# A change to a kernel

A Trainium2 kernel in raw Bass. Each change is traced through the code before it is run; then its result is given, and at the end why.

## The inputs

From the reference program:

~~~python
kernel_name = 'mk_gnn_resnorm_d1_gnn_r8_f7e9a5'
_drawn_inputs = setup_inputs
def setup_inputs(seed: int=0):
    np.random.seed(seed)
    _w = jnp.asarray
    def _rec_inputs():
        import jax
        import jax.numpy as jnp
        _gk = jax.random.key(seed)
        x = -0.000202 + 1 * jax.random.normal(jax.random.fold_in(_gk, 1), (12500, 64), jnp.float32)
        src = jax.random.randint(jax.random.fold_in(_gk, 2), (400000,), 0, 12500, jnp.int32)
        dst = jax.random.randint(jax.random.fold_in(_gk, 3), (400000,), 0, 12500, jnp.int32)
        _o = jnp.argsort(dst, stable=True)
        src = src[_o]
        dst = dst[_o]
        edge_attr_64 = -8.16379e-05 + 0.999858 * jax.random.normal(jax.random.fold_in(_gk, 12), (400000, 64), jnp.float32)
        edge_weight1 = jax.random.uniform(jax.random.fold_in(_gk, 13), (400000, 1), jnp.float32, 0.0, 0.999999)
        return (x, src, dst, edge_attr_64, edge_weight1)
    x, src, dst, edge_attr_64, edge_weight1 = _rec_inputs()
    def _L0_gnn_setup():
        import jax, jax.numpy as jnp
        import numpy as np
        N_SRC = 12500
        N_DST = 12500
        N_EDGES = 200000
        HID = 64
        key = jax.random.key(seed)
        ks = jax.random.split(key, 7)
        feat_src = jax.random.normal(ks[0], (N_SRC, HID), dtype=jnp.float32)
        review_feat = jax.random.normal(ks[1], (N_EDGES, HID), dtype=jnp.float32)
        edge_w = jax.random.uniform(ks[2], (N_EDGES, 1), dtype=jnp.float32)
        bound = float(np.sqrt(6.0 / (HID + HID)))
        node_w = jax.random.uniform(ks[3], (HID, HID), dtype=jnp.float32, minval=-bound, maxval=bound)
        review_w = jax.random.uniform(ks[4], (HID, HID), dtype=jnp.float32, minval=-bound, maxval=bound)
        src_idx = jax.random.randint(ks[5], (N_EDGES,), 0, N_SRC, dtype=jnp.int32)
        dst_idx = jax.random.randint(ks[6], (N_EDGES,), 0, N_DST, dtype=jnp.int32)
        return {'feat_src': feat_src, 'review_feat': review_feat, 'edge_w': edge_w, 'node_w': node_w, 'review_w': review_w, 'src_idx': src_idx, 'dst_idx': dst_idx}
    _L0_gnn_all = _L0_gnn_setup()
    _L0_gnn_in = {k: v for k, v in _L0_gnn_all.items() if k in ('node_w', 'review_w')}
    del _L0_gnn_all
    return {'x': x, 'src': src, 'dst': dst, 'edge_attr_64': edge_attr_64, 'edge_weight1': edge_weight1, 'L0_gnn_node_w': _L0_gnn_in['node_w'], 'L0_gnn_review_w': _L0_gnn_in['review_w']}
def setup_inputs(seed=0):
    import zlib
    import numpy as np
    out = dict(_drawn_inputs(seed))
    spreads = {}
    factors = {}
    for name, (base, spread) in spreads.items():
        noise = np.random.default_rng([zlib.crc32(name.encode()), seed]).standard_normal(out[name].shape)
        drawn = base * np.exp(spread * noise) if base else spread * noise
        out[name] = jnp.asarray(drawn.astype(out[name].dtype))
    for name, factor in factors.items():
        out[name] = (out[name] * factor).astype(out[name].dtype)
    return out
~~~

## The kernel

This version passes the check below. Parts that the changes do not touch are left out, as marked.

~~~python
from collections import namedtuple
from contextlib import ExitStack
import concourse.bass as bass
from concourse import mybir
ALU = mybir.AluOpType
ACT = mybir.ActivationFunctionType
F32 = mybir.dt.float32
F16 = mybir.dt.float16
BF16 = mybir.dt.bfloat16
I32 = mybir.dt.int32
U32 = mybir.dt.uint32
AX_X = mybir.AxisListType.X
P = 128
LO_BITS = 7
TILES = 25
CHUNK_SLOTS = 2
PARTS = 5
PART_BUFS = 3
WIN = 128
WIN_SHIFT = 7
GT = 18
HOT_BUFS = 3
SPAN = 7
UT = 16
SLOTS = 4
BATCH = 4
CYCLE = 16
UNITS = 116
STEPS = (2, 1, 2, 1, 2, 2, 1, 2, 1, 2)
LATE_UNITS = 4
PAD = 32
BEGUN = 2
FAR = -1000.0
LN_EPS = 1e-5
def build(nc, x, src, dst, attr, weight, node_w, review_w, out):
    NODES, F = x.shape
    EDGES = src.shape[0]
    CHUNK = P * TILES
    ALL_CHUNKS = EDGES // CHUNK
    GROUP = GT * P
    UNIT = UT * P
    COUNTED_FROM = UNITS * UNIT
    COUNTED = (EDGES - COUNTED_FROM) // P
    GROUPS = (COUNTED - 1) // GT + 1
    GT0 = COUNTED - (GROUPS - 1) * GT
    PER_PART = TILES // PARTS
    NS = GT * SPAN
    HI = (NODES - 1) // P + 1
    HALF = HI * SPAN // 2
    ROUND_GROUPS = len(STEPS)
    ROUNDS = (GROUPS - 1) // ROUND_GROUPS - 1
    BT = BATCH * UT
    BATCHES = UNITS // BATCH
    QUADS = P // PAD
    BLOCKS_U = UT // QUADS
    assert EDGES == ALL_CHUNKS * CHUNK and 2 * F == P
    assert sum(STEPS) == CYCLE and CYCLE == 4 * BATCH and SLOTS == BATCH and UNITS % BATCH == 0
    assert GROUPS - 1 == (ROUNDS + 1) * ROUND_GROUPS and UNITS == (ROUNDS + 1) * CYCLE + LATE_UNITS
    assert GT0 >= HOT_BUFS and GT % HOT_BUFS == 0 and UNITS <= P and GROUPS <= P
    assert TILES == PARTS * PER_PART and WIN == 1 << WIN_SHIFT and P == 1 << LO_BITS
    assert HI % 2 == 0 and HALF <= 512 and HI * SPAN <= 2048 and NS <= P and ALL_CHUNKS <= P
    MAX_WINDOWS = (NODES - 1) // WIN + 1
    ALL_WINDOWS = MAX_WINDOWS * ALL_CHUNKS
    late_rows = range(((UNITS - LATE_UNITS) * UNIT * NODES // EDGES - WIN) // P,
                      (UNITS * UNIT * NODES // EDGES + 2 * WIN) // P + 1)
    LATE_NODES = (late_rows[0] * P, (late_rows[-1] + 1) * P)
    J = 8
# ... lines 68 to 70 left out
    BLOCKS = len(blocks)
    late = [b for b, (h, _) in enumerate(blocks) if h in late_rows]
    early = [b for b in range(BLOCKS) if b not in late]
    ACT_BLOCKS = len(early) // 2 + 1
    assert late_rows[-1] + 1 < NODES // P and late_rows[0] > 0
    BY_P = NODES // P
    G_DST_DMAS = 1 + (GT - 1) // GT0 + 1
    with ExitStack() as ctx:
        def sb(name, shape, dt=F32):
            return ctx.enter_context(nc.sbuf_tensor(name, shape, dt))
        def ps(name, shape, dt=F32):
            return ctx.enter_context(nc.psum_tensor(name, shape, dt))
        def sem(name):
            return ctx.enter_context(nc.semaphore(name))
        sums = sb("sums", [P, NODES + WIN])
        rows = sb("rows", [P, SLOTS, UT, 2 * F])
        stage = [sb(f"stage{b}", [BT, 2, P], I32) for b in range(2)]
        stage_w = [sb(f"stage_w{b}", [BT, P]) for b in range(2)]
        unit_src = sb("unit_src", [BT, P])
        unit_rel = sb("unit_rel", [BT, P])
        unit_first = sb("unit_first", [BT, 1])
        first_at = sb("first_at", [BT, 2, BATCH * BLOCKS_U])
        first_mask = sb("first_mask", [BT, 2, BATCH * BLOCKS_U])
        quad_of = sb("quad_of", [BT, P])
        all_ones = sb("all_ones", [BT, P])
        part_i = sb("part_i", [P, 2], I32)
        part_f = sb("part_f", [P, 3])
        src_cols = sb("src_cols", [P, BATCH, BT], I32)
        rel_cols = sb("rel_cols", [P, BATCH, 2, BT])
        slot_dst = sb("slot_dst", [P, BATCH, BATCH * BLOCKS_U])
        unit_hot = [sb(f"unit_hot{b}", [P, UT, PAD]) for b in range(2)]
        slot_hot = [sb(f"slot_hot{b}", [P, BLOCKS_U, WIN]) for b in range(2)]
        unit_slots = [sb(f"unit_slots{b}", [P, BLOCKS_U * 2 * F]) for b in range(2)]
        x_tab = sb("x_tab", [P, HI, F])
        counts = sb("counts", [P, HI, NS])
        g_idx = sb("g_idx", [GT, 2, P], I32)
        g_w = sb("g_w", [GT, P])
        g_attr = sb("g_attr", [P, GT, F])
        hi_lo = sb("hi_lo", [GT, 2, P], I32)
# ... lines 110 to 125 left out
        column = sb("column", [P, WIN])
# ... lines 127 to 132 left out
        room = counts[:, :, :].rearrange("p h n -> p (h n)")
        def part(at, np_, shape, dt=F32):
            size = 1
            for n in shape:
                size *= n
            flat = room[0:np_, at:at + size]
            flat = flat.bitcast(dt) if dt != F32 else flat
            return at + size, flat.rearrange("p (a b) -> p a b", a=shape[0])
        at, g_dst = part(0, GROUPS, [GT, P], I32)
        at, g_lo_hi = part(at, GROUPS, [2, GT])
        at, g_wide = part(at, GROUPS, [2, GT])
        at, g_bad = part(at, GROUPS, [1, 8])
        at, u_dst = part(at, UNITS, [UT, P], I32)
        at, u_lo_hi = part(at, UNITS, [2, UT])
        at, u_wide = part(at, UNITS, [2, UT])
        at, u_bad = part(at, UNITS, [1, 8])
        at, u_last = part(at, UNITS, [1, 1])
        at, slot_far = part(at, NS, [2, GT])
        at, bad_row = part(at, 1, [1, GROUPS + UNITS])
        at, u_rows = part(at, 1, [2, UNITS])
        at, g_worst = part(at, 1, [1, 2])
        at, calm = part(at, 1, [4, LATE_UNITS])
# ... lines 155 to 157 left out
        at, dst_i = part(0, ALL_CHUNKS, [1, CHUNK], I32)
        at, ones = part(at, P, [1, P])
        at, lo_diag = part(at, ALL_CHUNKS, [1, ALL_CHUNKS])
        at, lo_hi_col = part(at, ALL_CHUNKS, [1, 2])
        at, lo_hi_row = part(at, 1, [2, ALL_CHUNKS])
        at, windows_i = part(at, 1, [2, ALL_CHUNKS], I32)
        at, windows_f = part(at, 1, [2, ALL_CHUNKS])
        at, lo_all = part(at, P, [1, ALL_CHUNKS])
        at, base_tab = part(at, 1, [1, ALL_CHUNKS], I32)
        at, window_tab = part(at, 1, [1, ALL_CHUNKS + 1], I32)
        at, src_sb = part(at, P, [CHUNK_SLOTS, TILES], I32)
        at, dst_sb = part(at, P, [CHUNK_SLOTS, TILES], I32)
        at, w_sb = part(at, P, [CHUNK_SLOTS, TILES])
        at, dst_left = part(at, P, [1, TILES])
        at, scatter = part(at, P, [PART_BUFS, PER_PART * WIN])
        assert at <= HI * NS
        w_both = sb("w_both", [F, 2 * F])
        w_t = sb("w_t", [2 * F, 2 * F])
        w_mean = sb("w_mean", [2 * F, 1])
        x_total = sb("x_total", [P, HI])
        size = 2 * J * F
        square = room[:, 0:size].rearrange("p (b j f) -> p b j f", b=2, j=J)
        var, std, rstd = (room[:, size + n * HI:size + (n + 1) * HI] for n in range(3))
        unit_ps = ps("unit_ps", [P, BLOCKS_U * 2 * F])
        count_ps = [ps(f"count_ps{b}", [P, 2, 512]) for b in range(2)]
        x_sums_ps = ps("x_sums_ps", [P, 512])
        attr_ps = ps("attr_ps", [P, 512])
        turn_ps = ps("turn_ps", [P, 512])
        table_ps, row_ps, w_t_ps = count_ps[0][:, 0, :], count_ps[0][:, 1, :], count_ps[1][:, 1, :]
        out_ps = [count_ps[b][:, :, :].rearrange("p a (j f) -> p (a j) f", f=2 * F) for b in range(2)]
        slot_rows_ps = x_sums_ps[0:NS, P:P + 2 * F]
        slot_window_ps = turn_ps[:, 256:256 + WIN]
        unit_window_ps = turn_ps[:, 384:384 + WIN]
        batch_ps = attr_ps[:, P:P + 3 * BT]
        first_ps = attr_ps[:, P + 3 * BT:P + 3 * BT + BATCH * BLOCKS_U]
        window_ps = unit_ps
        REL_COL = (W0 + 1) * GT
        g_dst_loaded = sem("g_dst_loaded")
        u_dst_loaded = sem("u_dst_loaded")
        w_loaded = sem("w_loaded")
        x_tab_loaded = sem("x_tab_loaded")
        pool_made = sem("pool_made")
# ... lines 200 to 216 left out
        unit_hot_made = sem("unit_hot_made")
        slot_hot_made = sem("slot_hot_made")
        unit_summed = sem("unit_summed")
        unit_copied = sem("unit_copied")
# ... lines 221 to 265 left out
        def by_partition(dram, c):
            return dram[bass.ds(c * CHUNK, CHUNK)].rearrange("(p k) -> p k", k=TILES)
        def tiles_of(g):
            return GT0 if isinstance(g, int) and g == 0 else GT
        def edges_of(g):
            if isinstance(g, int) and g == 0:
                return bass.ds(COUNTED_FROM, GT0 * P)
            return bass.ds(COUNTED_FROM + GT0 * P + (g - 1) * GROUP, GROUP)
        def tiles_before(g):
            return 0 if isinstance(g, int) and g == 0 else (g - 1) * GT + GT0
        weights = weight.rearrange("e a -> (e a)")
        def is_narrow(eng):
            return eng.value_load(flag_tab[0:1, 0:1], min_val=0, max_val=1)
        def is_calm(eng):
            return eng.value_load(flag_tab[0:1, 1:2], min_val=0, max_val=1)
# ... lines 281 to 283 left out
        def unit_at(r, i):
            return Unit(r * CYCLE + i, i % CYCLE, r * BATCH + i // BATCH)
        def batch_at(r, c):
            return Batch(r * BATCH + c, c % BATCH, c % 2, r * (BATCH // 2) + c // 2)
        def round_steps(r):
            i, adds = 0, r * (CYCLE + ROUND_GROUPS) + 1
            for n, size in enumerate(STEPS):
                units = [unit_at(r, k) for k in range(i, i + size)]
                begun = [k // BATCH for k in range(i, i + size) if k % BATCH == 0]
                batch = batch_at(r, begun[0] + 2) if begun else None
                if isinstance(r, int) and batch and batch.q >= BATCHES:
                    batch = None
                yield Step(r * ROUND_GROUPS + n + 1, units, batch, adds)
                i += size
                adds += size + 1
        last_units = [unit_at(ROUNDS + 1, i) for i in range(LATE_UNITS)]
        last_adds = (ROUNDS + 1) * (CYCLE + ROUND_GROUPS) + 1
        def each_unit(eng, do):
            with eng.Fori(0, ROUNDS + 1) as r:
                for i in range(CYCLE):
                    do(unit_at(r, i))
            for unit in last_units:
                do(unit)
        def at_chunk_slot(c):
            return c, c % CHUNK_SLOTS, c // CHUNK_SLOTS
        def each_chunk(eng, do):
            with eng.Fori(0, ALL_CHUNKS // CHUNK_SLOTS) as r:
                for s in range(CHUNK_SLOTS):
                    do(r * CHUNK_SLOTS + s, s, r)
            assert ALL_CHUNKS % CHUNK_SLOTS == 1
            return do(*at_chunk_slot(ALL_CHUNKS - 1))
        @block.sync
        def _(sp):
            def load_batch(batch):
                if not isinstance(batch.q, int) or batch.q >= 2:
                    sp.wait_ge(batch_turned, batch.q - 1)
                edges = bass.ds(batch.q * (BT * P), BT * P)
                for n, dram in enumerate((src, dst)):
                    sp.dma_start(stage[batch.stage][:, n, :], dram[edges].rearrange("(t e) -> t e", e=P)
                                 ).then_inc(batch_landed[batch.stage], 16)
                sp.dma_start(stage_w[batch.stage][:, :], weights[edges].rearrange("(t e) -> t e", e=P)
                             ).then_inc(batch_landed[batch.stage], 16)
            def load_attr(unit):
                s = unit.i % SLOTS
                if not isinstance(unit.u, int) or unit.u >= SLOTS:
                    sp.wait_ge(unit_summed, unit.u - SLOTS + 1 + BEGUN)
                sp.dma_start(rows[:, s, :, F:2 * F],
                             attr[bass.ds(unit.u * UNIT, UNIT), :].rearrange("(t e) f -> e t f", e=P)
                             ).then_inc(attr_landed[s], 16)
            def load_unit(unit):
                if unit.i % BATCH == 0:
                    c = unit.i // BATCH
                    batch = Batch(unit.b + 1, (c + 1) % BATCH, (c + 1) % 2, None)
                    if not isinstance(unit.b, int) or 2 <= batch.q < BATCHES:
                        load_batch(batch)
                load_attr(unit)
            def load_chunk(c, s, r):
                sp.wait_ge(slot_free[s], r + 1)
                sp.dma_start(src_sb[:, s, :], by_partition(src, c)).then_inc(src_landed[s], 16)
                sp.dma_start(dst_sb[:, s, :], by_partition(dst, c)).then_inc(edge_landed[s], 16)
                sp.dma_start(w_sb[:, s, :], by_partition(weights, c)).then_inc(edge_landed[s], 16)
                sp.dma_start(chunk_rows[:, s, :, F:2 * F],
                             attr[bass.ds(c * CHUNK, CHUNK), :].rearrange("(p k) f -> p k f", k=TILES)
                             ).then_inc(edge_landed[s], 16)
            for c in range(2):
                load_batch(batch_at(0, c))
            sp.dma_start(u_dst, dst[0:COUNTED_FROM].rearrange("(u t e) -> u t e", t=UT, e=P)).then_inc(u_dst_loaded, 16)
            sp.dma_start(g_dst[1:GROUPS, :, :], dst[COUNTED_FROM + GT0 * P:EDGES].rearrange(
                "(g t e) -> g t e", t=GT, e=P)).then_inc(g_dst_loaded, 16)
# ... lines 353 to 369 left out
            with sp.Else():
                for s in range(SLOTS):
                    sp.wait_ge(attr_landed[s], 16)
                    sp.wait_ge(gathered[s], 16 * UT)
                sp.dma_start(dst_i[:, 0, :], dst.rearrange("(c e) -> c e", e=CHUNK)).then_inc(chunk_dst_loaded, 16)
                each_chunk(sp, load_chunk)
# ... lines 376 to 389 left out
        def _(pool):
            def gather_unit(unit):
                s, c = unit.i % SLOTS, unit.i // BATCH
                pool.wait_ge(src_ready, unit.b + 1)
                if not isinstance(unit.u, int) or unit.u >= SLOTS:
                    pool.wait_ge(unit_summed, unit.u - SLOTS + 1 + BEGUN)
                pool.sem_inc(gathers_begun, 1)
                for t in range(UT):
                    k = unit.i % BATCH * UT + t
                    pool.indirect_dma_start(
                        out=rows[:, s, t, 0:F], out_offset=None, in_=x,
                        in_offset=bass.IndirectOffsetOnAxis(ap=src_cols[:, c, k:k + 1].bitcast(U32), axis=0),
                    ).then_inc(gathered[s], 16)
            def gather_chunk(c, s, r):
                pool.wait_ge(src_landed[s], (r + 1) * 16)
                pool.wait_ge(slot_free[s], r + 1)
                pool.sem_inc(gathers_begun, 1)
                for k in range(TILES):
                    pool.indirect_dma_start(
                        out=chunk_rows[:, s, k, 0:F], out_offset=None, in_=x,
                        in_offset=bass.IndirectOffsetOnAxis(ap=src_sb[:, s, k:k + 1].bitcast(U32), axis=0),
                    ).then_inc(chunk_gathered[s][k // PER_PART], 16)
            pool.memset(ident[:, :], 0.0).then_inc(masks_made, 1)
            pool.memset(first_mask[:, 0, :], 1.0).then_inc(masks_made, 1)
            pool.memset(first_mask[:, 1, :], 0.0).then_inc(masks_made, 1)
            pool.iota(quad_of[:, :], pattern=[[1, QUADS], [0, PAD]], base=0, channel_multiplier=0,
                      allow_small_or_imprecise_dtypes=True).then_inc(masks_made, 1)
            pool.iota(part_i[:, 0:1], pattern=[[0, 1]], base=0, channel_multiplier=1).then_inc(masks_made, 1)
            pool.iota(column[:, :], pattern=[[1, WIN]], base=0, channel_multiplier=0,
                      allow_small_or_imprecise_dtypes=True).then_inc(masks_made, 1)
            pool.wait_ge(masks_made, 6)
            pool.affine_select(out=ident[:, :], in_=ident[:, :], compare_op=ALU.not_equal, fill=1.0,
                               base=0, pattern=[[-1, P]], channel_multiplier=1).then_inc(masks_made, 1)
            pool.affine_select(out=first_mask[:, 0, :], in_=first_mask[:, 0, :], compare_op=ALU.is_ge, fill=0.0,
                               base=0, pattern=[[-QUADS, BATCH * BLOCKS_U]], channel_multiplier=1
                               ).then_inc(masks_made, 1)
            pool.affine_select(out=first_mask[:, 1, :].rearrange("p (u b) -> p u b", u=BATCH),
                               in_=first_mask[:, 1, :].rearrange("p (u b) -> p u b", u=BATCH),
                               compare_op=ALU.not_equal, fill=-1.0,
                               base=0, pattern=[[-UT, BATCH], [0, BLOCKS_U]], channel_multiplier=1
                               ).then_inc(masks_made, 1)
            pool.wait_ge(masks_made, 9)
            pool.affine_select(out=first_mask[:, 0, :], in_=first_mask[:, 0, :], compare_op=ALU.is_ge, fill=0.0,
                               base=QUADS - 1, pattern=[[QUADS, BATCH * BLOCKS_U]], channel_multiplier=-1
                               ).then_inc(masks_made, 1)
            pool.memset(spread[:, :], 1.0).then_inc(pool_made, 1)
            pool.memset(fold[:, :], 0.0).then_inc(pool_made, 1)
            pool.iota(count16[:, :], pattern=[[1, HI * SPAN]], base=0, channel_multiplier=0,
                      allow_small_or_imprecise_dtypes=True).then_inc(pool_made, 1)
            pool.iota(slot_far[:, 0, :], pattern=[[-SPAN, GT]], base=0, channel_multiplier=1,
                      allow_small_or_imprecise_dtypes=True).then_inc(pool_made, 1)
            pool.wait_ge(pool_made, 4)
            pool.affine_select(out=fold[:, :], in_=fold[:, :], compare_op=ALU.not_equal, fill=1.0,
                               base=0, pattern=[[-1, F]], channel_multiplier=1).then_inc(pool_made, 1)
            pool.affine_select(out=spread[:, :], in_=spread[:, :], compare_op=ALU.is_ge, fill=0.0,
                               base=0, pattern=[[1, NS]], channel_multiplier=-SPAN).then_inc(pool_made, 1)
            pool.wait_ge(pool_made, 6)
            pool.affine_select(out=fold[:, :], in_=fold[:, :], compare_op=ALU.not_equal, fill=1.0,
                               base=-F, pattern=[[-1, F]], channel_multiplier=1).then_inc(pool_made, 1)
            pool.affine_select(out=spread[:, :], in_=spread[:, :], compare_op=ALU.is_ge, fill=0.0,
                               base=SPAN - 1, pattern=[[-1, NS]], channel_multiplier=SPAN).then_inc(pool_made, 1)
            for i in range(SLOTS):
                gather_unit(unit_at(0, i))
# ... lines 453 to 461 left out
            with pool.Else():
                for s in range(SLOTS):
                    pool.wait_ge(attr_landed[s], 16)
                    pool.wait_ge(gathered[s], 16 * UT)
                each_chunk(pool, gather_chunk)
            for n, b in enumerate((early + late)[ACT_BLOCKS:]):
# ... lines 468 to 473 left out
        def _(dve):
            steps = 0
            def step(ins):
                nonlocal steps
                steps += 1
                ins.then_inc(dve_step, 1)
                dve.wait_ge(dve_step, steps)
            def prepare_batch(batch):
                dve.wait_ge(batch_landed[batch.stage], (batch.k + 1) * 48)
                if not isinstance(batch.q, int) or batch.q >= 1:
                    dve.wait_ge(batch_turned, batch.q)
                src_i, dst_i = stage[batch.stage][:, 0, :], stage[batch.stage][:, 1, :]
                dve.tensor_reduce(unit_first[:, :], dst_i, AX_X, ALU.min).then_inc(batch_step, 1)
                dve.tensor_copy(unit_src[:, :], src_i)
                dve.wait_ge(batch_step, batch.q + 1)
                dve.tensor_scalar(unit_rel[:, :], dst_i, unit_first[:, 0:1], None, ALU.subtract)
                dve.tensor_scalar(first_at[:, :, :], first_mask[:, :, :], unit_first[:, 0:1], None, ALU.mult
                                  ).then_inc(batch_prepared, 1)
            def take_src(batch):
                dve.wait_ge(batch_read, batch.q + 1)
                dve.tensor_copy(src_cols[:, batch.buf, :], batch_ps[:, 0:BT]).then_inc(src_ready, 1)
            def make_unit_hot(unit):
                h, k = unit.i % 2, unit.i % BATCH * UT
                dve.wait_ge(batch_read, unit.b + 1)
                dve.wait_ge(unit_summed, unit.u - 1 + BEGUN)
                hot = unit_hot[h][:, :, 0:SPAN]
                rel, w = (rel_cols[:, unit.i // BATCH, n, k:k + UT].unsqueeze(2).to_broadcast([P, UT, SPAN])
                          for n in range(2))
                dve.tensor_tensor(hot, column[:, 0:SPAN].unsqueeze(1).to_broadcast([P, UT, SPAN]), rel, ALU.is_equal
                                  ).then_inc(unit_hot_made, 1)
                dve.wait_ge(unit_hot_made, unit.u * 2 + 1)
                dve.tensor_tensor(hot, hot, w, ALU.mult).then_inc(unit_hot_made, 1)
            def make_slot_hot(unit):
                k = unit.i % BATCH * BLOCKS_U
                dve.wait_ge(batch_read, unit.b + 1)
                dve.wait_ge(unit_multiplied, unit.u - 1 + BEGUN)
                dve.tensor_tensor(slot_hot[unit.i % 2][:, :, :],
                                  column[:, :].unsqueeze(1).to_broadcast([P, BLOCKS_U, WIN]),
                                  slot_dst[:, unit.i // BATCH, k:k + BLOCKS_U].unsqueeze(2).to_broadcast(
                                      [P, BLOCKS_U, WIN]), ALU.is_equal).then_inc(slot_hot_made, 1)
            def copy_unit(unit):
                dve.wait_ge(unit_summed, unit.u + 1 + BEGUN)
                dve.tensor_copy(unit_slots[unit.i % 2][:, :], unit_ps[:, :]).then_inc(unit_copied, 1)
            def add_unit(unit, before):
                base = dve.value_load(unit_tab[0:1, bass.ds(unit.u, 1)], min_val=0, max_val=NODES - 1)
                dve.wait_ge(added, before)
                dve.wait_ge(unit_multiplied, unit.u + 1 + BEGUN)
                dve.tensor_tensor(sums[:, bass.ds(base, WIN)], sums[:, bass.ds(base, WIN)], unit_window_ps, ALU.add
                                  ).then_inc(added, 1)
            def add_chunk(c, s, r, first=None):
                base = dve.value_load(base_tab[0:1, 0, bass.ds(c, 1)], min_val=0, max_val=NODES - 1)
                if first is None:
                    first = dve.value_load(window_tab[0:1, 0, bass.ds(c, 1)], min_val=0, max_val=ALL_WINDOWS)
# ... lines 527 to 531 left out
                with dve.Fori(first, until) as w:
# ... lines 533 to 549 left out
                    dve.tensor_tensor(sums[:, bass.ds(to, WIN)], sums[:, bass.ds(to, WIN)],
                                      window_ps[:, 0:WIN], ALU.add).then_inc(window_added, 1)
                dve.sem_inc(slot_free[s], 1)
                return until
# ... lines 554 to 598 left out
            def make_hot(g, tiles):
                n0 = tiles_before(g)
                for t in tiles:
                    h = t % HOT_BUFS
                    if t >= HOT_BUFS:
                        dve.wait_ge(counted, n0 + t - HOT_BUFS + 1)
                    dve.tensor_scalar(hot_key[h][:, :], count16[:, :], cols[:, KEY, t:t + 1], None, ALU.is_equal)
                    made = dve.scalar_tensor_tensor(
                        hot_lo[h][:, :, :], count16[:, 0:P].unsqueeze(1).to_broadcast([P, 3, P]), cols[:, LO, t:t + 1],
                        cols[:, W1:W0 + 1, t].unsqueeze(2).to_broadcast([P, 3, P]), ALU.is_equal, ALU.mult)
                    made.then_inc(hot_ready, 1)
# ... lines 610 to 622 left out
            def make_slots_hot(g):
                dve.wait_ge(cols_ready, g + 1)
                dve.tensor_scalar(slot_scatter[:, :], column[0:NS, :], slot_rel[:, 0:1], None, ALU.is_equal
                                  ).then_inc(slots_hot, 1)
            def add_slots(g, before):
                base = dve.value_load(group_tab[0:1, bass.ds(g, 1)], min_val=0, max_val=NODES - 1)
                dve.wait_ge(added, before)
                dve.wait_ge(slots_multiplied, g + 1)
                dve.tensor_tensor(sums[:, bass.ds(base, WIN)], sums[:, bass.ds(base, WIN)],
                                  slot_window_ps, ALU.add).then_inc(added, 1)
            def total_nodes():
                dve.wait_ge(x_tab_loaded, 32 if NODES % P else 16)
                for h0, j in blocks:
                    made = dve.tensor_reduce(x_total[:, h0:h0 + j], x_tab[:, h0:h0 + j, :], AX_X, ALU.add)
                made.then_inc(totals_ready, 1)
                dve.wait_ge(totals_ready, 1)
            def centre(b):
                h0, j = blocks[b]
                y = x_tab[:, h0:h0 + j, :]
                dve.scalar_tensor_tensor(y, x_total[:, h0:h0 + j].unsqueeze(2).to_broadcast([P, j, F]), -1.0 / F, y,
                                         ALU.mult, ALU.add).then_inc(centred, 1)
# ... lines 644 to 661 left out
                        dve.wait_ge(std_ready, before + n - 1)
                        dve.reciprocal(rstd[:, h0:h0 + j], std[:, h0:h0 + j]).then_inc(rstd_ready, 1)
            def sums_are_ready(adds):
                dve.wait_ge(added, adds)
                dve.sem_inc(sums_ready, 1)
            dve.wait_ge(masks_made, 6)
            step(dve.tensor_scalar(part_i[:, 1:2], part_i[:, 0:1], QUADS - 1, None, ALU.bitwise_and))
            step(dve.tensor_copy(part_f[:, 0:1], part_i[:, 1:2]))
            dve.tensor_scalar(quad_of[:, :], quad_of[:, :], part_f[0:BT, 0:1], None, ALU.is_equal)
            dve.memset(all_ones[:, :], 1.0)
            step(dve.tensor_scalar(part_i[:, 1:2], part_i[:, 0:1], PAD - 1, None, ALU.bitwise_and))
            step(dve.tensor_copy(part_f[:, 1:2], part_i[:, 1:2]))
            step(dve.tensor_scalar(part_f[:, 2:3], part_f[:, 1:2], float(SPAN), FAR, ALU.is_ge, ALU.mult))
            step(dve.tensor_tensor(part_f[:, 1:2], part_f[:, 1:2], part_f[:, 2:3], ALU.add))
            dve.wait_ge(masks_made, 10)
            prepare_batch(batch_at(0, 0))
            for h in range(2):
                dve.memset(unit_hot[h][:, :, :], 0.0)
            dve.memset(eps[:, :], LN_EPS)
            dve.memset(x_sums[:, :], 0.0)
# ... lines 682 to 734 left out
            step(dve.tensor_reduce(g_worst[:, 0, 0:1], bad_row[:, 0, :], AX_X, ALU.max))
            dve.tensor_scalar(flag_tab[:, 0:1], g_worst[:, 0, 0:1], 0.0, None, ALU.is_equal).then_inc(tables_ready, 1)
            dve.wait_ge(w_turned, 1)
            step(dve.tensor_reduce(w_mean[:, :], w_t_ps[:, 0:F], AX_X, ALU.add))
# ... lines 739 to 778 left out
                def run_steps(r, after):
                    steps_ = list(round_steps(r))
                    for at, next_ in zip(steps_, [*(s.units for s in steps_[1:]), after]):
                        step_of(at, next_[0:1])
# ... lines 783 to 817 left out
        def _(act):
            def load_rows(g):
                nt = tiles_of(g)
                for dram, to in ((src, g_idx[0:nt, 0, :]), (dst, g_idx[0:nt, 1, :]), (weights, g_w[0:nt, :])):
                    act.dma_start(to, dram[edges_of(g)].rearrange("(t e) -> t e", e=P)).then_inc(g_rows_landed, 16)
            def load_attr(g):
                act.dma_start(g_attr[:, 0:tiles_of(g), :], attr[edges_of(g), :].rearrange("(t e) f -> e t f", e=P)
                              ).then_inc(g_attr_landed, 16)
            def read_batch(batch):
                act.wait_ge(batch_turned, batch.q + 1)
                act.activation(slot_dst[:, batch.buf, :], first_ps, ACT.Identity, bias=part_f[:, 1:2])
                act.activation(rel_cols[:, batch.buf, :, :].rearrange("p n t -> p (n t)"), batch_ps[:, BT:3 * BT],
                               ACT.Copy).then_inc(batch_read, 1)
            def copy_unit(unit):
                act.wait_ge(unit_summed, unit.u + 1 + BEGUN)
                act.wait_ge(unit_multiplied, unit.u - 1 + BEGUN)
                act.activation(unit_slots[unit.i % 2][:, :], unit_ps[:, :], ACT.Copy).then_inc(unit_copied, 1)
            def read_cols(g):
                act.wait_ge(turned, g + 1)
                if not isinstance(g, int) or g >= 1:
                    act.wait_ge(slots_hot, g)
                nt = tiles_of(g)
                act.activation(slot_rel[0:nt * SPAN, :], turn_ps[0:nt * SPAN, REL_COL:REL_COL + 1], ACT.Identity,
                               bias=slot_no[0:nt * SPAN, 0:1])
                act.activation(cols[:, :, 0:nt], turn_ps[:, 0:REL_COL].rearrange("p (q t) -> p q t", t=GT)[:, :, 0:nt],
                               ACT.Copy).then_inc(cols_ready, 1)
            def read_slots(g):
                act.wait_ge(slots_turned, g + 1)
                act.activation(slot_rows[:, :], slot_rows_ps, ACT.Copy).then_inc(slots_read, 1)
            def read_counts(g, tiles):
                n0 = tiles_before(g)
                for t in tiles:
                    act.wait_ge(counted, n0 + t + 1)
                    if t == 0 and not (isinstance(g, int) and g == 0):
                        act.wait_ge(x_summed, g)
                    act.activation(
                        counts[:, :, t * SPAN:(t + 1) * SPAN].rearrange("p (a h) d -> p a h d", a=2),
                        count_ps[t % 2][:, :, 0:HALF].rearrange("p a (h d) -> p a h d", d=SPAN), ACT.Copy
                    ).then_inc(counts_read, 1)
            def read_attr(g):
                for odd in range(2):
                    half = slice(odd * F, (odd + 1) * F)
                    tiles = slice(odd, tiles_of(g), 2)
                    last = act.activation(attr_sums[half, :].rearrange("p (t d) -> p t d", d=SPAN)[:, tiles, :],
                                          attr_ps[half, 0:NS].rearrange("p (t d) -> p t d", d=SPAN)[:, tiles, :],
                                          ACT.Copy)
                last.then_inc(attr_read, 1)
            def read_x_sums(g):
                act.wait_ge(x_summed, g + 1)
                ns = tiles_of(g) * SPAN
                act.activation(x_sums[:, 0:ns], x_sums_ps[:, 0:ns], ACT.Copy).then_inc(x_read, 1)
            act.sem_inc(unit_copied, BEGUN)
            load_rows(0)
# ... lines 871 to 913 left out
            def square_and_root(n):
                h0, j = blocks[(early + late)[n]]
                act.wait_ge(out_added, n + 1)
                if n >= 2:
                    act.wait_ge(var_ready, n - 1)
                act.activation(square[:, n % 2, 0:j, :], x_tab[:, h0:h0 + j, :], ACT.Square).then_inc(squared, 1)
                act.wait_ge(var_ready, n + 1)
                act.activation(std[:, h0:h0 + j], var[:, h0:h0 + j], ACT.Sqrt, bias=eps[:, :], scale=1.0 / F
                               ).then_inc(std_ready, 1)
# ... lines 923 to 933 left out
        def _(pe):
            def turn_batch(batch):
                pe.wait_ge(batch_prepared, batch.q + 1)
                if not isinstance(batch.q, int) or batch.q >= 1:
                    pe.wait_ge(batch_read, batch.q)
                    pe.wait_ge(src_ready, batch.q)
                pe.matmul(first_ps, quad_of[:, :], first_at[:, 0, :], start=True, stop=False)
                pe.matmul(first_ps, all_ones[:, :], first_at[:, 1, :], start=False, stop=True)
                for n, from_ in enumerate((unit_src, unit_rel, stage_w[batch.stage])):
                    done = pe.transpose(batch_ps[:, n * BT:(n + 1) * BT], from_[:, :], ident[0:BT, 0:BT])
                done.then_inc(batch_turned, 1)
            def sum_unit(unit):
                s, h = unit.i % SLOTS, unit.i % 2
                pe.wait_ge(unit_hot_made, unit.u * 2 + 2)
                pe.wait_ge(attr_landed[s], (unit.b + 1) * 16)
                pe.wait_ge(gathered[s], (unit.b + 1) * (16 * UT))
                pe.wait_ge(unit_copied, unit.u + BEGUN)
                for b in range(BLOCKS_U):
                    for j in range(QUADS):
                        t = b * QUADS + j
                        done = pe.matmul(unit_ps[j * PAD:(j + 1) * PAD, b * 2 * F:(b + 1) * 2 * F],
                                         unit_hot[h][:, t, :], rows[:, s, t, :], start=True, stop=True)
                done.then_inc(unit_summed, 1)
            def multiply_unit(unit, before):
                pe.wait_ge(unit_copied, unit.u + 1 + BEGUN)
                pe.wait_ge(slot_hot_made, unit.u + 1)
                pe.wait_ge(added, before)
                for b in range(BLOCKS_U):
                    done = pe.matmul(unit_window_ps, unit_slots[unit.i % 2][:, b * 2 * F:(b + 1) * 2 * F],
                                     slot_hot[unit.i % 2][:, b, :], start=(b == 0), stop=(b == BLOCKS_U - 1))
                done.then_inc(unit_multiplied, 1)
            def sum_chunk(c, s, r, first=None):
                if first is None:
                    first = pe.value_load(window_tab[0:1, 0, bass.ds(c, 1)], min_val=0, max_val=ALL_WINDOWS)
                until = pe.value_load(window_tab[0:1, 0, bass.ds(c + 1, 1)], min_val=0, max_val=ALL_WINDOWS)
                with pe.Fori(first, until) as w:
                    pe.wait_ge(edge_landed[s], (r + 1) * 48)
                    pe.wait_ge(window_added, w + 1)
                    for k in range(TILES):
                        if k % PER_PART == 0:
                            pe.wait_ge(scatter_ready[k // PER_PART], w + 1)
                            pe.wait_ge(chunk_gathered[s][k // PER_PART], (r + 1) * (16 * PER_PART))
                        q, i = divmod(k, PER_PART)
                        done = pe.matmul(window_ps[:, 0:WIN], chunk_rows[:, s, k, :],
                                         scatter[:, q % PART_BUFS, i * WIN:(i + 1) * WIN],
                                         start=(k == 0), stop=(k == TILES - 1))
                        if i == PER_PART - 1 and q < PARTS - PART_BUFS:
                            done.then_inc(part_used[q], 1)
                    done.then_inc(window_summed, 1)
                return until
            def turn_cols(g):
                pe.wait_ge(prepared, g + 1)
                if not isinstance(g, int) or g >= 1:
                    pe.wait_ge(cols_ready, g)
                nt = tiles_of(g)
                pe.matmul(turn_ps[0:nt * SPAN, REL_COL:REL_COL + 1], spread[0:nt, 0:nt * SPAN], tile_first[0:nt, 0:1],
                          start=True, stop=True)
                for q in range(W0):
                    pe.transpose(turn_ps[:, q * GT:q * GT + nt], packed[0:nt, q, :], ident[0:nt, 0:nt])
                pe.transpose(turn_ps[:, W0 * GT:W0 * GT + nt], g_w[0:nt, :], ident[0:nt, 0:nt]).then_inc(turned, 1)
# ... lines 994 to 1010 left out
            def wait_attr(g):
                pe.wait_ge(g_attr_landed, (g + 1) * 16)
                if not isinstance(g, int) or g >= 1:
                    pe.wait_ge(attr_read, g)
            def sum_x(g, batch=None):
# ... lines 1016 to 1019 left out
                for hi in range(HI):
# ... lines 1021 to 1027 left out
                    done = pe.matmul(x_sums_ps[half * F:(half + 1) * F, 0:ns], x_tab[:, hi, :], counts[:, hi, 0:ns],
                                     start=(hi < 2), stop=(hi >= HI - 2))
                done.then_inc(x_summed, 1)
            def turn_slots(g):
                pe.wait_ge(x_read, g + 1)
                pe.wait_ge(attr_read, g + 1)
                pe.matmul(slot_rows_ps[:, 0:F], x_sums[:, :], fold[:, :], start=True, stop=True)
                pe.matmul(slot_rows_ps[:, F:2 * F], attr_sums[:, :], fold[:, :], start=True, stop=True
                          ).then_inc(slots_turned, 1)
            def multiply_slots(g, before):
                pe.wait_ge(added, before)
                pe.wait_ge(slots_read, g + 1)
                pe.wait_ge(slots_hot, g + 1)
                pe.matmul(slot_window_ps, slot_rows[:, :], slot_scatter[:, :], start=True, stop=True
                          ).then_inc(slots_multiplied, 1)
            def multiply_out(which, before, ready):
                pe.wait_ge(sums_ready, ready)
                for n, b in enumerate(which, before):
                    h0, j = blocks[b]
                    if n >= 2:
                        pe.wait_ge(out_added, n - 1)
                    for i in range(j):
                        last = pe.matmul(out_ps[n % 2][:, i, :], sums[:, (h0 + i) * P:(h0 + i + 1) * P], w_t[:, :],
                                         start=True, stop=True)
                    last.then_inc(out_multiplied, 1)
# ... lines 1053 to 1091 left out
                def run_steps(r):
                    batch = None
                    for at in round_steps(r):
                        step_of(at, batch)
                        batch = at.batch
# ... lines 1097 to 1111 left out
            with pe.Else():
# ... lines 1113 to 1118 left out
                pe.matmul(table_ps[:, 0:ALL_CHUNKS], ones[0:ALL_CHUNKS, 0, :], lo_diag[:, 0, :],
                          start=True, stop=True).then_inc(chunk_turned, 1)
                pe.wait_ge(chunk_tables, 1)
                each_chunk(pe, sum_chunk)
                multiply_out(early, 0, 2)
            multiply_out(late, len(early), 2)
INPUTS = ["x", "src", "dst", "edge_attr_64", "edge_weight1", "L0_gnn_node_w", "L0_gnn_review_w"]
def kernel(**inputs):
# ... lines 1127 to 1131 left out
    for name in INPUTS:
        a = np.ascontiguousarray(inputs[name])
        arrays[name] = a
        args.append(nc.dram_tensor(name, a.shape, mybir.dt.from_np(a.dtype), kind="ExternalInput").ap())
    out = nc.dram_tensor("out", arrays["x"].shape, F32, kind="ExternalOutput").ap()
# ... lines 1137 to 1140 left out
~~~

## The check

Each version is built for the chip and then run in the instruction-level simulator with its race detector on. The run must end, and the outputs must be finite and agree with the reference within bounds. A version can fail by a data race, a semaphore race, a deadlock, NaN or inf, wrong values, a read of memory that it has not written, or a refusal by the build. The simulator fills memory that was never written with NaN and refuses most reads of bytes that still belong to an earlier tile.

## Change 1, to the kernel above

~~~diff
--- before.py
+++ after.py
@@ -29,6 +29,7 @@
 STEPS = (2, 1, 2, 1, 2, 2, 1, 2, 1, 2)
 LATE_UNITS = 4
 PAD = 32
+SUB = 8
 BEGUN = 2
 FAR = -1000.0
 LN_EPS = 1e-5
@@ -52,7 +53,8 @@
     BT = BATCH * UT
     BATCHES = UNITS // BATCH
     QUADS = P // PAD
-    BLOCKS_U = UT // QUADS
+    STACK = UT // QUADS
+    assert STACK * SUB == PAD and SPAN <= SUB
     assert EDGES == ALL_CHUNKS * CHUNK and 2 * F == P
     assert sum(STEPS) == CYCLE and CYCLE == 4 * BATCH and SLOTS == BATCH and UNITS % BATCH == 0
     assert GROUPS - 1 == (ROUNDS + 1) * ROUND_GROUPS and UNITS == (ROUNDS + 1) * CYCLE + LATE_UNITS
@@ -89,18 +91,18 @@
         unit_src = sb("unit_src", [BT, P])
         unit_rel = sb("unit_rel", [BT, P])
         unit_first = sb("unit_first", [BT, 1])
-        first_at = sb("first_at", [BT, 2, BATCH * BLOCKS_U])
-        first_mask = sb("first_mask", [BT, 2, BATCH * BLOCKS_U])
+        first_at = sb("first_at", [BT, 2, BATCH])
+        first_mask = sb("first_mask", [BT, 2, BATCH])
         quad_of = sb("quad_of", [BT, P])
         all_ones = sb("all_ones", [BT, P])
         part_i = sb("part_i", [P, 2], I32)
         part_f = sb("part_f", [P, 3])
         src_cols = sb("src_cols", [P, BATCH, BT], I32)
         rel_cols = sb("rel_cols", [P, BATCH, 2, BT])
-        slot_dst = sb("slot_dst", [P, BATCH, BATCH * BLOCKS_U])
-        unit_hot = [sb(f"unit_hot{b}", [P, UT, PAD]) for b in range(2)]
-        slot_hot = [sb(f"slot_hot{b}", [P, BLOCKS_U, WIN]) for b in range(2)]
-        unit_slots = [sb(f"unit_slots{b}", [P, BLOCKS_U * 2 * F]) for b in range(2)]
+        slot_dst = sb("slot_dst", [P, BATCH, BATCH])
+        unit_hot = [sb(f"unit_hot{b}", [P, STACK, QUADS * PAD + SUB]) for b in range(2)]
+        slot_hot = [sb(f"slot_hot{b}", [P, WIN]) for b in range(2)]
+        unit_slots = [sb(f"unit_slots{b}", [P, 2 * F]) for b in range(2)]
         x_tab = sb("x_tab", [P, HI, F])
         counts = sb("counts", [P, HI, NS])
         g_idx = sb("g_idx", [GT, 2, P], I32)
@@ -178,7 +180,7 @@
         size = 2 * J * F
         square = room[:, 0:size].rearrange("p (b j f) -> p b j f", b=2, j=J)
         var, std, rstd = (room[:, size + n * HI:size + (n + 1) * HI] for n in range(3))
-        unit_ps = ps("unit_ps", [P, BLOCKS_U * 2 * F])
+        unit_ps = ps("unit_ps", [P, 512])
         count_ps = [ps(f"count_ps{b}", [P, 2, 512]) for b in range(2)]
         x_sums_ps = ps("x_sums_ps", [P, 512])
         attr_ps = ps("attr_ps", [P, 512])
@@ -189,8 +191,8 @@
         slot_window_ps = turn_ps[:, 256:256 + WIN]
         unit_window_ps = turn_ps[:, 384:384 + WIN]
         batch_ps = attr_ps[:, P:P + 3 * BT]
-        first_ps = attr_ps[:, P + 3 * BT:P + 3 * BT + BATCH * BLOCKS_U]
-        window_ps = unit_ps
+        first_ps = attr_ps[:, P + 3 * BT:P + 3 * BT + BATCH]
+        window_ps = unit_ps[:, 0:WIN]
         REL_COL = (W0 + 1) * GT
         g_dst_loaded = sem("g_dst_loaded")
         u_dst_loaded = sem("u_dst_loaded")
@@ -412,7 +414,7 @@
             pool.memset(ident[:, :], 0.0).then_inc(masks_made, 1)
             pool.memset(first_mask[:, 0, :], 1.0).then_inc(masks_made, 1)
             pool.memset(first_mask[:, 1, :], 0.0).then_inc(masks_made, 1)
-            pool.iota(quad_of[:, :], pattern=[[1, QUADS], [0, PAD]], base=0, channel_multiplier=0,
+            pool.iota(quad_of[:, :], pattern=[[1, QUADS], [QUADS, STACK], [0, SUB]], base=0, channel_multiplier=0,
                       allow_small_or_imprecise_dtypes=True).then_inc(masks_made, 1)
             pool.iota(part_i[:, 0:1], pattern=[[0, 1]], base=0, channel_multiplier=1).then_inc(masks_made, 1)
             pool.iota(column[:, :], pattern=[[1, WIN]], base=0, channel_multiplier=0,
@@ -421,16 +423,15 @@
             pool.affine_select(out=ident[:, :], in_=ident[:, :], compare_op=ALU.not_equal, fill=1.0,
                                base=0, pattern=[[-1, P]], channel_multiplier=1).then_inc(masks_made, 1)
             pool.affine_select(out=first_mask[:, 0, :], in_=first_mask[:, 0, :], compare_op=ALU.is_ge, fill=0.0,
-                               base=0, pattern=[[-QUADS, BATCH * BLOCKS_U]], channel_multiplier=1
+                               base=0, pattern=[[-UT, BATCH]], channel_multiplier=1
                                ).then_inc(masks_made, 1)
-            pool.affine_select(out=first_mask[:, 1, :].rearrange("p (u b) -> p u b", u=BATCH),
-                               in_=first_mask[:, 1, :].rearrange("p (u b) -> p u b", u=BATCH),
+            pool.affine_select(out=first_mask[:, 1, :], in_=first_mask[:, 1, :],
                                compare_op=ALU.not_equal, fill=-1.0,
-                               base=0, pattern=[[-UT, BATCH], [0, BLOCKS_U]], channel_multiplier=1
+                               base=0, pattern=[[-UT, BATCH]], channel_multiplier=1
                                ).then_inc(masks_made, 1)
             pool.wait_ge(masks_made, 9)
             pool.affine_select(out=first_mask[:, 0, :], in_=first_mask[:, 0, :], compare_op=ALU.is_ge, fill=0.0,
-                               base=QUADS - 1, pattern=[[QUADS, BATCH * BLOCKS_U]], channel_multiplier=-1
+                               base=UT - 1, pattern=[[UT, BATCH]], channel_multiplier=-1
                                ).then_inc(masks_made, 1)
             pool.memset(spread[:, :], 1.0).then_inc(pool_made, 1)
             pool.memset(fold[:, :], 0.0).then_inc(pool_made, 1)
@@ -496,24 +497,23 @@
                 h, k = unit.i % 2, unit.i % BATCH * UT
                 dve.wait_ge(batch_read, unit.b + 1)
                 dve.wait_ge(unit_summed, unit.u - 1 + BEGUN)
-                hot = unit_hot[h][:, :, 0:SPAN]
-                rel, w = (rel_cols[:, unit.i // BATCH, n, k:k + UT].unsqueeze(2).to_broadcast([P, UT, SPAN])
-                          for n in range(2))
-                dve.tensor_tensor(hot, column[:, 0:SPAN].unsqueeze(1).to_broadcast([P, UT, SPAN]), rel, ALU.is_equal
-                                  ).then_inc(unit_hot_made, 1)
+                hot = unit_hot[h][:, :, 0:QUADS * PAD].rearrange("p q (j c) -> p q j c", j=QUADS)[:, :, :, 0:SPAN]
+                shape = [P, STACK, QUADS, SPAN]
+                rel, w = (rel_cols[:, unit.i // BATCH, n, k:k + UT].rearrange("p (q j) -> p q j", q=STACK)
+                          .unsqueeze(3).to_broadcast(shape) for n in range(2))
+                number = column[:, 0:SPAN].unsqueeze(1).unsqueeze(1).to_broadcast(shape)
+                dve.tensor_tensor(hot, number, rel, ALU.is_equal).then_inc(unit_hot_made, 1)
                 dve.wait_ge(unit_hot_made, unit.u * 2 + 1)
                 dve.tensor_tensor(hot, hot, w, ALU.mult).then_inc(unit_hot_made, 1)
             def make_slot_hot(unit):
-                k = unit.i % BATCH * BLOCKS_U
+                k = unit.i % BATCH
                 dve.wait_ge(batch_read, unit.b + 1)
                 dve.wait_ge(unit_multiplied, unit.u - 1 + BEGUN)
-                dve.tensor_tensor(slot_hot[unit.i % 2][:, :, :],
-                                  column[:, :].unsqueeze(1).to_broadcast([P, BLOCKS_U, WIN]),
-                                  slot_dst[:, unit.i // BATCH, k:k + BLOCKS_U].unsqueeze(2).to_broadcast(
-                                      [P, BLOCKS_U, WIN]), ALU.is_equal).then_inc(slot_hot_made, 1)
+                dve.tensor_scalar(slot_hot[unit.i % 2][:, :], column[:, :], slot_dst[:, unit.i // BATCH, k:k + 1],
+                                  None, ALU.is_equal).then_inc(slot_hot_made, 1)
             def copy_unit(unit):
                 dve.wait_ge(unit_summed, unit.u + 1 + BEGUN)
-                dve.tensor_copy(unit_slots[unit.i % 2][:, :], unit_ps[:, :]).then_inc(unit_copied, 1)
+                dve.tensor_copy(unit_slots[unit.i % 2][:, :], unit_ps[:, 0:2 * F]).then_inc(unit_copied, 1)
             def add_unit(unit, before):
                 base = dve.value_load(unit_tab[0:1, bass.ds(unit.u, 1)], min_val=0, max_val=NODES - 1)
                 dve.wait_ge(added, before)
@@ -665,11 +665,11 @@
                 dve.wait_ge(added, adds)
                 dve.sem_inc(sums_ready, 1)
             dve.wait_ge(masks_made, 6)
-            step(dve.tensor_scalar(part_i[:, 1:2], part_i[:, 0:1], QUADS - 1, None, ALU.bitwise_and))
+            step(dve.tensor_scalar(part_i[:, 1:2], part_i[:, 0:1], UT - 1, None, ALU.bitwise_and))
             step(dve.tensor_copy(part_f[:, 0:1], part_i[:, 1:2]))
             dve.tensor_scalar(quad_of[:, :], quad_of[:, :], part_f[0:BT, 0:1], None, ALU.is_equal)
             dve.memset(all_ones[:, :], 1.0)
-            step(dve.tensor_scalar(part_i[:, 1:2], part_i[:, 0:1], PAD - 1, None, ALU.bitwise_and))
+            step(dve.tensor_scalar(part_i[:, 1:2], part_i[:, 0:1], SUB - 1, None, ALU.bitwise_and))
             step(dve.tensor_copy(part_f[:, 1:2], part_i[:, 1:2]))
             step(dve.tensor_scalar(part_f[:, 2:3], part_f[:, 1:2], float(SPAN), FAR, ALU.is_ge, ALU.mult))
             step(dve.tensor_tensor(part_f[:, 1:2], part_f[:, 1:2], part_f[:, 2:3], ALU.add))
@@ -831,7 +831,7 @@
             def copy_unit(unit):
                 act.wait_ge(unit_summed, unit.u + 1 + BEGUN)
                 act.wait_ge(unit_multiplied, unit.u - 1 + BEGUN)
-                act.activation(unit_slots[unit.i % 2][:, :], unit_ps[:, :], ACT.Copy).then_inc(unit_copied, 1)
+                act.activation(unit_slots[unit.i % 2][:, :], unit_ps[:, 0:2 * F], ACT.Copy).then_inc(unit_copied, 1)
             def read_cols(g):
                 act.wait_ge(turned, g + 1)
                 if not isinstance(g, int) or g >= 1:
@@ -948,19 +948,19 @@
                 pe.wait_ge(attr_landed[s], (unit.b + 1) * 16)
                 pe.wait_ge(gathered[s], (unit.b + 1) * (16 * UT))
                 pe.wait_ge(unit_copied, unit.u + BEGUN)
-                for b in range(BLOCKS_U):
+                hot = unit_hot[h][:, :, :].rearrange("p q c -> p (q c)")
+                for q in range(STACK):
                     for j in range(QUADS):
-                        t = b * QUADS + j
-                        done = pe.matmul(unit_ps[j * PAD:(j + 1) * PAD, b * 2 * F:(b + 1) * 2 * F],
-                                         unit_hot[h][:, t, :], rows[:, s, t, :], start=True, stop=True)
+                        at = (q * QUADS + j) * PAD
+                        done = pe.matmul(unit_ps[j * PAD:(j + 1) * PAD, 0:2 * F], hot[:, at:at + PAD],
+                                         rows[:, s, q * QUADS + j, :], start=(q == 0), stop=(q == STACK - 1))
                 done.then_inc(unit_summed, 1)
             def multiply_unit(unit, before):
                 pe.wait_ge(unit_copied, unit.u + 1 + BEGUN)
                 pe.wait_ge(slot_hot_made, unit.u + 1)
                 pe.wait_ge(added, before)
-                for b in range(BLOCKS_U):
-                    done = pe.matmul(unit_window_ps, unit_slots[unit.i % 2][:, b * 2 * F:(b + 1) * 2 * F],
-                                     slot_hot[unit.i % 2][:, b, :], start=(b == 0), stop=(b == BLOCKS_U - 1))
+                done = pe.matmul(unit_window_ps, unit_slots[unit.i % 2][:, :], slot_hot[unit.i % 2][:, :],
+                                 start=True, stop=True)
                 done.then_inc(unit_multiplied, 1)
             def sum_chunk(c, s, r, first=None):
                 if first is None:
~~~

### Trace

1. Hunks in order.
- `SUB = 8` is added. `BLOCKS_U` becomes `STACK` (16 // 4 = 4), with an assert.
- `first_at` and `first_mask` shrink to [64, 2, 4], and `slot_dst` to [128, 4, 4].
- `unit_hot` becomes [128, 4, 136], `slot_hot` [128, 128] and `unit_slots` [128, 128].
- `unit_ps` is spelled [P, 512]. `first_ps` is 4 columns of the `attr_ps` bank. `window_ps` is a slice.
- The Pool `iota` of `quad_of` gets three pattern levels. Three `affine_select` calls on `first_mask` change pattern or base.
- `make_unit_hot` writes a 4-level view. `make_slot_hot` becomes a `tensor_scalar`. Both `copy_unit` bodies read `unit_ps[:, 0:2 * F]`.
- The masks for `part_f` become UT - 1 and SUB - 1.
- `sum_unit` accumulates over q. `multiply_unit` becomes one matmul.

2. Asserts and space. STACK * SUB = 4 * 8 = 32 = PAD, and SPAN = 7 <= 8. `unit_hot` grows from 512 to 544 words in each of two copies, which is +256 bytes per partition. `slot_hot` and `unit_slots` each drop from 512 to 128 words in two copies, which is -6144 bytes. SBUF use falls. `unit_ps` was 4 * 128 = 512 columns, so it keeps its single bank. `window_ps[:, 0:WIN]` in `sum_chunk` still lies inside the slice.

3. Do the shifted windows pick the right columns? The write of tile (q, j) lands at flat word q*136 + j*32 + c, with c = 0..6. The read begins at `at = (q * QUADS + j) * PAD` = q*128 + j*32, so the data sits at 8q + c inside the 32-word window.
- q=0, j=0: written 0..6, window 0..31, offset 0.
- q=1, j=2: written 200..206, window 192..223, offset 8.
- q=3, j=3: written 504..510, window 480..511, offset 24..30, inside 544.

4. Can a window catch a neighbour's data? For q=3, j=0 the window is 384..415. Row 2's last tile is at 272+96 = 368..374, below it, and row 3's j=0 is at 408..414. For q=0, j=3 the window is 96..127, and row 1 begins at 136. For q=3, j=1 the window is 416..447: the j=0 data ends at 414 and j=1 lies at 440..446. Each window holds exactly one tile's seven columns.

5. Who writes the other 25 columns of a window? `dve.memset(unit_hot[h][:, :, :], 0.0)` covers all 544 words, the eight padding words of each row included, and no later printed write touches them. The memset precedes the hot writes on the Vector queue, and PE waits for `unit_hot_made` >= 2u+2 from a later instruction there. The old code also read memset columns (7..31 of each tile) under that same wait. No NaN enters.

6. Are the 4-level operands legal for `tensor_tensor`? Free levels of `hot` are [136,4], [32,4], [1,7]. `rel` has [4,4], [1,4], [0,7], and `number` has [0,4], [0,4], [1,7]. That is three free levels each. The Trainium skill's DVE scalar-operand page gives this instruction three 3-D patterns, and its SBUF page says partitions are carried separately by a channel count, so three free levels fit. Tile k + 4q + j of `rel_cols` pairs with `rows[:, s, q * QUADS + j, :]`, so edges and weights match.

7. Does the interleaved accumulation lose a partial sum? PE order is q=0 with j=0..3 (start=True), then q=1..3 (start=False). For j=0, the outputs go to partitions 0..31; the starts of j=1, 2 and 3 follow at partitions 32, 64 and 96. The skill's PSUM page says `first_mm` clears the bank only on the quadrants written, and groups in different quadrants are independent. Quadrant 0's bits therefore survive, and q=1..3 add there. All four matmuls name the same 32 partitions and 128 columns, so every addressed element has its bit set by q=0. Row 32j + 8q + d holds tile 4q+j, slot d; slot 7 is zero.

8. Is `unit_ps` reused safely? `sum_unit(u)` waits `unit_copied` >= u + 2. With the initial `act.sem_inc(unit_copied, BEGUN)`, u=0 needs 2, u=1 needs 3 (unit 0 copied), and u=115 needs 117 (units 0..114 copied). The copy waits `unit_summed` >= u+3, fired by the last matmul (q=3, j=3). MATMULs complete in order, so all sixteen are done and no read meets a PE write in the bank.

9. Does `slot_dst` follow the new row order? The iota gives p = 32j + 8q + s the value j + 4q. `part_f` column 0 is t & 15, so `quad_of[t, p]` is 1 exactly for t mod 16 = 4q+j. Row p=0 picks tile 0; p=72 (j=2, q=1) picks 6; p=127 picks 15. The levels multiply to 4*4*8 = 128, the width of `quad_of`.

10. Masks. The first select keeps t - 16u >= 0 and the later one keeps 15 + 16u - t >= 0: u=0 keeps 0..15, u=2 keeps 32..47, u=3 keeps 48..63. Mask 1 is -1 only at t = 16u. The two matmuls give first[16u+4q+j] - first[16u]. The bias is p & 7, with 7 becoming 7 - 1000, so the dead slot never equals a column in 0..127. `masks_made` still reaches 6, 9 and 10: the same ten increments remain.

11. `make_slot_hot` indexes `slot_dst[:, unit.i // BATCH, k:k + 1]` with k = unit.i % 4. Unit 0 reads (0,0), unit 6 reads (1,2), and i=15 reads (3,3), all inside [4, 4]. It is an fp32 [P,1] pointer scalar, written by ACT before the second activation that increments `batch_read`. The wait on `batch_read` >= b+1 remains, as does `unit_multiplied` >= u+1, which covers unit u-2 on the same parity buffer.

12. `multiply_unit`: K=128 slots, M=128 features, N=128 window columns, start and stop true, output in `unit_window_ps`. All 128 rows of `unit_slots` are written by the copy. The old four blocks summed the same sixteen tiles; now one contraction over the rows does. `unit_multiplied` is still incremented once per unit, so counts elsewhere keep their meaning. The same `added` wait guards the `turn_ps` bank.

13. `first_ps` is columns 320..323 of the `attr_ps` bank, inside 512, and its matmul pair and order are unchanged. The callers in `step_of` are left out, but the printed helpers keep all waits and increments one for one.

14. Weighing: no step left a fault. The riskiest new access is the accumulation of four interleaved groups in one bank; it is closed by `unit_ps[j * PAD:(j + 1) * PAD, 0:2 * F]`, which puts each group in its own quadrant, beside the zeroed padding that makes the shifted windows exact. The forecast is that the version passes.

Verdict before the run: it passes the check (chance of passing: 93 in 100).

### Result

The version passed the check.

## Why change 1 passed

A near version failed with a data race:

~~~text
PsumBankConflict: PSUM bank conflict (core 0): DVE READ(unit_ps) and the earlier PE WRITE(unit_ps) both use PSUM bank 0, partitions 0-31, and nothing orders them: the earlier instruction is PE instruction #18093 and engine DVE is only synchronized with PE instructions through #18080.
Prior Instruction I-16247 :  PE Matmult out=[dt.float32@unit_ps_set+128:[[512, 32], [1, 128]]] in=[dt.float32@rows_set+3584:[[8192, 128], [1, 128]], dt.float32@unit_hot1_set+384:[[544, 128], [1, 32]]] start_tensor_calc=False stop_tensor_calc=True tile_size=(128, 32) tile_position=(0, 0) 
[cut]
~~~

From that version to this one (the hunks that bear on the fault; one other is left out):

~~~diff
--- before.py
+++ after.py
@@ -181,5 +181,5 @@
         square = room[:, 0:size].rearrange("p (b j f) -> p b j f", b=2, j=J)
         var, std, rstd = (room[:, size + n * HI:size + (n + 1) * HI] for n in range(3))
-        unit_ps = ps("unit_ps", [P, 4, 2 * F])
+        unit_ps = ps("unit_ps", [P, 512])
         count_ps = [ps(f"count_ps{b}", [P, 2, 512]) for b in range(2)]
         x_sums_ps = ps("x_sums_ps", [P, 512])
@@ -514,5 +514,5 @@
             def copy_unit(unit):
                 dve.wait_ge(unit_summed, unit.u + 1 + BEGUN)
-                dve.tensor_copy(unit_slots[unit.i % 2][:, :], unit_ps[:, unit.i % 2, :]).then_inc(unit_copied, 1)
+                dve.tensor_copy(unit_slots[unit.i % 2][:, :], unit_ps[:, 0:2 * F]).then_inc(unit_copied, 1)
             def add_unit(unit, before):
                 base = dve.value_load(unit_tab[0:1, bass.ds(unit.u, 1)], min_val=0, max_val=NODES - 1)
@@ -832,5 +832,5 @@
                 act.wait_ge(unit_summed, unit.u + 1 + BEGUN)
                 act.wait_ge(unit_multiplied, unit.u - 1 + BEGUN)
-                act.activation(unit_slots[unit.i % 2][:, :], unit_ps[:, unit.i % 2, :], ACT.Copy).then_inc(unit_copied, 1)
+                act.activation(unit_slots[unit.i % 2][:, :], unit_ps[:, 0:2 * F], ACT.Copy).then_inc(unit_copied, 1)
             def read_cols(g):
                 act.wait_ge(turned, g + 1)
@@ -948,10 +948,10 @@
                 pe.wait_ge(attr_landed[s], (unit.b + 1) * 16)
                 pe.wait_ge(gathered[s], (unit.b + 1) * (16 * UT))
-                pe.wait_ge(unit_copied, unit.u - 1 + BEGUN)
+                pe.wait_ge(unit_copied, unit.u + BEGUN)
                 hot = unit_hot[h][:, :, :].rearrange("p q c -> p (q c)")
                 for q in range(STACK):
                     for j in range(QUADS):
                         at = (q * QUADS + j) * PAD
-                        done = pe.matmul(unit_ps[j * PAD:(j + 1) * PAD, h, :], hot[:, at:at + PAD],
+                        done = pe.matmul(unit_ps[j * PAD:(j + 1) * PAD, 0:2 * F], hot[:, at:at + PAD],
                                          rows[:, s, q * QUADS + j, :], start=(q == 0), stop=(q == STACK - 1))
                 done.then_inc(unit_summed, 1)
~~~

The likeliest break is the single PSUM bank of `unit_ps`, which PE writes for each unit and DVE or ACT must finish reading before PE writes the next. `pe.wait_ge(unit_copied, unit.u + BEGUN)` holds PE until the previous unit's copy is done: with 2 added at the start, unit 1 needs 3. The near version waited on `unit.u - 1 + BEGUN` and alternated `unit_ps[..., h, :]`. Its 4 x 128 fp32 columns are 2048 bytes, one bank, so the halves are disjoint columns but not disjoint banks.

The message shows this: PE writes `unit_ps_set+128` (h = 1). `rows_set+3584` is slot 1, tile 12, and `unit_hot1_set+384` is q = 3, j = 0. The DVE read on partitions 0-31 is likely `copy_unit` of the neighbouring unit's half. The bank rule is stated by the message and by the Trainium skill's PSUM page, which adds that disjoint columns still collide on the chip. No chip run of either version is given (not run).

Accumulation holds because each j has its own 32-partition quadrant, so its start clears no other group's bits (PSUM page). The shifted windows hold because q*136 + 32j lies 8q past q*128 + 32j and the rest is zeroed by the memset.

The trace in hindsight. The forecast was right. Step 8 decided it: it counted the `unit_copied` wait and saw that no PE write meets a read in the bank. Steps 3 to 5 and 7 close the window and accumulation risks, though step 14 ranked accumulation above the bank handover. Step 8's `unit_summed` >= u+3 and step 11's `unit_multiplied` count rest on starting increments not printed; only the one for `unit_copied` is. Step 13 rests on the callers in `step_of`, also left out. The pass settles those for the simulator, along with the build's acceptance of the operands in step 6.

To carry over. When a change packs or alternates matmul outputs inside one PSUM tensor, count bytes to see whether the parts share a 2 KiB bank and quadrant, then check that PE's wait covers the last read of that bank, not only of the same columns.
